# A change to a kernel

A Trainium2 kernel in raw Bass. Each change is traced through the code before it is run; then its result is given, and at the end why.

## The inputs

From the reference program:

~~~python
kernel_name = 'mk_adaln_ffn_d1_seqx_r4_36aad2'
~~~

The reference program's inputs, by name, type and shape:

~~~text
x: float32 [32, 64, 512]
itok_B_1_198: int32 [32]
L0_cond_weights: float32 [200, 64, 64]
L0_ffn_gate_W_packed: int32 [4096, 256]
L0_ffn_gate_scales: float32 [4096, 16]
L0_ffn_up_W_packed: int32 [4096, 256]
L0_ffn_up_scales: float32 [4096, 16]
L0_ffn_down_W_packed: int32 [512, 2048]
L0_ffn_down_scales: float32 [512, 128]
~~~

## The kernel

This version passes the check below. Parts that the changes do not touch are left out, as marked.

~~~python
from contextlib import ExitStack
import concourse.bass as bass
from concourse import mybir
F32 = mybir.dt.float32
F16 = mybir.dt.float16
I32 = mybir.dt.int32
U16 = mybir.dt.uint16
U32 = mybir.dt.uint32
ALU = mybir.AluOpType
ACT = mybir.ActivationFunctionType
AX = mybir.AxisListType
P = 128
G = 4
R = 32
N = 512
# ... lines 16 to 21 left out
EXP_BITS = 0x7F800000
CODE_MASK = 0x8E00
CODE_EXP = 14
GATE, UP, DOWN = range(3)
# ... lines 26 to 29 left out
X, V, Z = range(3)
BANK_OF = {1: V, 6: V, 7: V, 4: V, 2: X, 5: Z, 3: Z}
OPENS = (1, 2, 5)
C22, C11, C21, C12 = range(4)
QUAD_BANK = {C11: X, C21: V, C12: Z, C22: X}
# ... lines 35 to 38 left out
FIRST_ORDER = ((GATE, C11), "tile 0", (GATE, C21), "tile 1", (UP, C11), "turn", (UP, C21), "spread", (GATE, C12),
               (GATE, C22), (UP, C12), (UP, C22))
SECOND_ORDER = (0, 1, (GATE, C11), (GATE, C21), 2, (UP, C11), 3, (UP, C21), 4, (GATE, C12), 5, (GATE, C22), 6,
                (UP, C12), 7, (UP, C22))
PRODUCT = {key: n for n, key in enumerate(k for k in UNIT_ORDER if type(k) is tuple)}
FIRST_PRODUCT = {key: n for n, key in enumerate(k for k in FIRST_ORDER if type(k) is tuple)}
SUM = {key: n for n, key in enumerate((C11, C22, C12))}
COPY = {key: n for n, key in enumerate((1, 6, 7))}
KEPT_AT = {1: 0, 6: 1, 7: 2}
QUAD_AT = {C11: 0, C12: 1, C22: 2}
QUAD = {key: n for n, key in enumerate((C11, C22, C21, C12))}
FIRST_QUAD = {key: n for n, key in enumerate((C11, C21, C12, C22))}
# ... lines 51 to 56 stand in the diff
    SAMPLES, _, D = cond_w.shape
    MLP = gate_q.shape[0]
    TOK = B * D
    TT = TOK // P
    KC = H // P
    PAIRS = MLP // (2 * P)
    UNITS = 2 * PAIRS
    HP = R // 2
    SCALES = MLP * H // R // P
    LOADS = 2 * G
    assert C == 64 and D == 64 and TT == 2 * TILES and KC == 4 and H == N
    ctx = ExitStack()
    with ctx:
        def sb(name, shape, dt):
            return ctx.enter_context(nc.sbuf_tensor(name, shape, dt))
        def sem(name):
            return ctx.enter_context(nc.semaphore(name))
        acc = sb("acc", [P, TT, H], F32)
        hidden = sb("hidden", [P, 2, OPERANDS, 2, 2, N], F16)
        w_hi = sb("w_hi", [P, 2, 2, OPERANDS, 2, P], F16)
        w_lo = sb("w_lo", [P, 2, 2, OPERANDS, 2, P], F16)
        w_down = sb("w_down", [P, 2, 3, 2, H], F16)
        split = sb("split", [P, 2, 2, QUADS, N], F16)
        packed = sb("packed", [P, 3, N], I32)
        scales = sb("scales", [P, 3, 32], F32)
        scale_now = sb("scale_now", [P, 3, 32], F32)
        shifted = sb("shifted", [P, 2, N], I32)
# ... lines 84 to 89 left out
        h_full = sb("h_full", [P, KC, 2 * N], F32)
        w_max = sb("w_max", [P, 3], F32)
        w_top = sb("w_top", [P, 3], F32)
        w_factor = sb("w_factor", [P, 3], F32)
        h_max = sb("h_max", [P, 2, TILES // 2 + 1], F32)
        h_most = sb("h_most", [P, 2], F32)
        behind = sb("behind", [P, P], I32)
        identity = sb("identity", [P, P], F32)
        ones = sb("ones", [3, P], F32)
        w_largest = sb("w_largest", [3, 1], F32)
        w_diagonal = sb("w_diagonal", [3, 3], F32)
        h_largest = sb("h_largest", [1, 2], F32)
        h_top = sb("h_top", [P, 2], F32)
# ... lines 103 to 106 left out
        down_unit = sb("down_unit", [P, 2], F32)
# ... lines 108 to 110 left out
        who_first = sb("who_first", [1, B], I32)
        held_first = sb("held_first", [1, B], I32)
        held_full = sb("held_full", [1, B], F32)
        chan = sb("chan", [P, TT], I32)
        row = sb("row", [P, TT], U32)
        bank = ctx.enter_context(nc.psum_tensor("bank", [P, 8, N], F32))
        all_scales = hidden[:, 1].rearrange("p o s k t -> p (o s k t)")[:, 0:2 * 3 * (SCALES + 1)].bitcast(
            F32).rearrange("p (k s) -> p k s", k=3)
        mix = split[:, 0, 1].rearrange("p q t -> p (q t)").bitcast(F32).rearrange("p (t d) -> p t d", d=D)
        raw = [h_full, hidden[:, 1, T4:].rearrange("p o s k t -> p (o s k t)").bitcast(F32).rearrange(
# ... lines 121 to 126 stand in the diff
        def both_banks(n):
            return bank[:, 2 * BANK_OF[n]:2 * BANK_OF[n] + 2, :]
        def quad_bank(kind, q):
            return bank[:, 2 * QUAD_BANK[q] + kind, :]
        def half_bank(n, b):
            return bank[:, 2 * n + b, :].rearrange("p (k i d) -> p k i d", k=KC, i=2)
        def down_bank(k):
            return bank[:, 6 + k % 2, :]
        x_loaded = [sem(f"x_loaded{k}") for k in range(TT // 2)]
        who_first_loaded = sem("who_first_loaded")
        who_first_held = sem("who_first_held")
        chan_made = sem("chan_made")
        who_held = sem("who_held")
        who_spread = sem("who_spread")
        row_made = sem("row_made")
        scales_loaded = [sem(f"scales_loaded{k}") for k in range(3)]
        least_set = sem("least_set")
        w_max_done = sem("w_max_done")
        behind_made = sem("behind_made")
        identity_made = sem("identity_made")
        w_max_turned = sem("w_max_turned")
        w_largest_done = sem("w_largest_done")
        w_diagonal_done = sem("w_diagonal_done")
        w_top_done = sem("w_top_done")
        w_power_done = sem("w_power_done")
        w_factor_done = sem("w_factor_done")
        h_ready = sem("h_ready")
        h_full_done = sem("h_full_done")
# ... lines 155 to 159 left out
        h_power_done = sem("h_power_done")
# ... lines 161 to 169 left out
        mix_gathered = [sem(f"mix_gathered{k}") for k in range(TT)]
# ... lines 171 to 182 left out
        tile_done = sem("tile_done")
# ... lines 184 to 189 left out
        acc_done = sem("acc_done")
        stored = sem("stored")
        x_tok = x.rearrange("(t b) c h -> t (b c) h", b=2)
        out_tok = out.rearrange("(t b) c h -> t (b c) h", b=2)
# ... lines 194 to 211 left out
        def col(i, kind, c):
            return w_col[:, piece(i, kind, c) % 4, :]
# ... lines 214 to 220 left out
        def operand_half(j, lo, which):
            if which == B12:
                return spare[(2 if j else 0) if not lo else (0 if j else 1)]
            return hidden[:, j, which, lo]
        def load_x(engine, k):
            tiles = slice(k * 2, k * 2 + 2)
            engine.dma_start(acc[:, tiles, :], x_tok[tiles].rearrange("t p h -> p t h")).then_inc(x_loaded[k], 16)
        def load_packed(engine, i, kind):
            words, scale = ((gate_q, gate_s), (up_q, up_s), (down_q, down_s))[kind]
            run = 2 if kind == DOWN else KC
            for g in range(G):
                to = slice(g * R, (g + 1) * R)
# ... lines 233 to 235 left out
                else:
                    w_from = words[i * 2 * P:(i + 1) * 2 * P, g * KC * HP:(g + 1) * KC * HP]
                    s_from = scale[i * 2 * P:(i + 1) * 2 * P, g * KC:(g + 1) * KC]
                engine.dma_start(packed[to, kind, :].rearrange("r (b w) -> r b w", w=run * HP),
                                 w_from.rearrange("(b r) w -> r b w", r=R)).then_inc(packed_loaded[kind], 16)
                engine.dma_start(scales[to, kind, :].rearrange("r (b k) -> r b k", k=run),
                                 s_from.rearrange("(b r) k -> r b k", r=R)).then_inc(packed_loaded[kind], 16)
# ... lines 243 to 250 left out
        def _(sp):
            sp.dma_start(who_first[:, :], itok.rearrange("(o b) -> o b", o=1)).then_inc(who_first_loaded, 16)
            def load(i, kind):
                if i:
                    sp.wait_ge(shift_done, 6 * (i - 1) + 2 * kind + 2)
                    sp.wait_ge(scale_done, 3 * (i - 1) + kind + 1)
                load_packed(nc.sync, i, kind)
            def load_scales(kind):
                sp.dma_start(all_scales[:, kind, 0:SCALES],
                             (gate_s, up_s, down_s)[kind].rearrange("(p n) k -> p (n k)", p=P)
                             ).then_inc(scales_loaded[kind], 16)
            load_x(nc.sync, 2)
# ... lines 263 to 272 stand in the diff
            load_packed(nc.sync, 0, UP)
            for k in (5, 6, 7):
                load_x(nc.sync, k)
            load_packed(nc.sync, 0, DOWN)
# ... lines 277 to 286 stand in the diff
                nc.gpsimd.iota(chan[b * C:(b + 1) * C, :], [[0, TT]], base=0,
# ... lines 288 to 294 stand in the diff
                    in_=cond_w.rearrange("s c d -> (s c) d"),
                    in_offset=bass.IndirectOffsetOnAxis(ap=row[:, t:t + 1], axis=0)
                ).then_inc(gathered, 16)
            def scale(i, kind, c):
                pool.wait_ge(codes_done, 3 * i + kind + 1)
                pool.wait_ge(scale_done, 3 * i + kind + 1)
                if piece(i, kind, c) >= 2:
                    pool.wait_ge(w_col_done, piece(i, kind, c) - 1)
                nc.gpsimd.tensor_tensor(
                    w_row[:, c, :].rearrange("p (b i t) -> p t b i", t=2, i=HP),
                    codes[:, :, c * 256:(c + 1) * 256].bitcast(F16).rearrange("p t (b i) -> p t b i", i=HP),
                    scale_now[:, kind, c * 16:(c + 1) * 16].unsqueeze(1).unsqueeze(3).to_broadcast([P, 2, 16, HP]),
                    ALU.mult).then_inc(w_row_done, 1)
            def sums(i, kind):
                a1, a2 = (col(i, kind, c).rearrange("p (a k r) -> p k a r", k=KC, r=R) for c in range(2))
                s = [w_sum[:, n].rearrange("p k (a r) -> p k a r", r=R) for n in range(4)]
                done = 4 * (2 * (i - 1) + kind)
                pool.wait_ge(w_col_done, piece(i, kind, 1) + 1)
                if done:
                    pool.wait_ge(w_hi_done, half(i, GATE, 3) if kind == UP else half(i - 1, UP, 3))
                    pool.wait_ge(w_lo_done, half(i, GATE, 3) if kind == UP else half(i - 1, UP, 3))
                nc.gpsimd.tensor_tensor(s[0], a2[:, 0:2], a2[:, 2:4], ALU.add).then_inc(w_sum_done, 1)
                nc.gpsimd.tensor_tensor(s[2], a1[:, 0:2], a2[:, 0:2], ALU.subtract).then_inc(w_sum_done, 1)
                pool.wait_ge(w_sum_done, done + 1)
# ... lines 319 to 332 stand in the diff
                        lo[:, FIRST21:FIRST22 + 1].rearrange("p o k (a r) -> p (o k) a r", r=R), a2,
                        hi[:, FIRST21:FIRST22 + 1].rearrange("p o k (a r) -> p (o k) a r", r=R),
                        ALU.subtract).then_inc(w_lo_done, 1)
                    return
                pool.wait_ge(w_hi_done, half(i, kind, 3))
                pool.wait_ge(w_sum_done, 4 * (2 * (i - 1) + kind) + 4)
                nc.gpsimd.tensor_tensor(lo[:, S1:S4 + 1], w_sum[:, :], hi[:, S1:S4 + 1],
                                        ALU.subtract).then_inc(w_lo_done, 1)
                nc.gpsimd.tensor_tensor(
                    lo[:, A22].rearrange("p k (a r) -> p k a r", r=R), a2[:, 2:4],
                    hi[:, A22].rearrange("p k (a r) -> p k a r", r=R), ALU.subtract).then_inc(w_lo_done, 1)
            def down_lo(i, c):
                pool.wait_ge(w_hi_done, half(i, DOWN, c + 1))
                nc.gpsimd.tensor_tensor(
                    w_down[:, i % 2, 1, :, c * 256:(c + 1) * 256].rearrange("p k (b r) -> p k b r", r=R),
                    col(i, DOWN, c).rearrange("p (b k r) -> p k b r", k=2, r=R),
                    w_down[:, i % 2, 0, :, c * 256:(c + 1) * 256].rearrange("p k (b r) -> p k b r", r=R),
                    ALU.subtract).then_inc(w_lo_done, 1)
            def hidden_lo(j, which):
                pool.wait_ge(h_hi_done[j], operand(which))
                if j and which == B12:
                    pool.wait_ge(product_done, products_before(1))
                nc.gpsimd.tensor_tensor(operand_half(j, 1, which), scaled_of(j, which), operand_half(j, 0, which),
                                        ALU.subtract).then_inc(h_lo_done[j], 1)
# ... lines 357 to 364 stand in the diff
                    scale(0, DOWN, 0)
                    scale(0, DOWN, 1)
                    hidden_lo(0, B12)
                    hidden_lo(0, B22)
                    scale(1, GATE, 0)
                    scale(1, GATE, 1)
                    down_lo(0, 0)
                    down_lo(0, 1)
                elif u == 1:
                    sums(1, GATE)
                    hidden_lo(1, B12)
                    hidden_lo(1, B22)
                    hidden_lo(0, T1)
# ... lines 378 to 386 stand in the diff
                    scale(1, DOWN, 1)
                    down_lo(1, 0)
                    down_lo(1, 1)
                elif i < PAIRS and u % 2 == 0:
                    scale(i, GATE, 0)
                    scale(i, GATE, 1)
                    if u == 2:
                        for which in (T1, T2, T3, T4):
# ... lines 395 to 407 stand in the diff
                    down_lo(i, 0)
                    down_lo(i, 1)
        @block.scalar
        def _(act):
            def keep_half(j, n, b):
                act.wait_ge(h_ready, TILES * j + 2 * n + b + 1)
                t = 2 * n if j else H_ORDER[2 * n]
                nc.scalar.activation(
                    raw[j][:, :, t * P:(t + 2) * P].rearrange("p k (i b d) -> p k i b d", i=2, b=2)[:, :, :, b],
                    half_bank(n, b), ACT.Copy).then_inc(h_full_done, 1)
# ... lines 418 to 430 left out
            def weights_hi(i, kind, stage):
                hi = w_hi[:, i % 2, kind]
                if stage == 3:
                    act.wait_ge(w_sum_done, 4 * (2 * (i - 1) + kind) + 4)
                    nc.scalar.activation(hi[:, S1:S4 + 1], w_sum[:, :], ACT.Copy).then_inc(w_hi_done, 1)
                    return
                act.wait_ge(w_col_done, piece(i, kind, stage - 1) + 1)
                if i >= 2:
                    act.wait_ge(product_done, products_before(2 * (i - 1)))
                a = col(i, kind, stage - 1).rearrange("p (a k r) -> p k a r", k=KC, r=R)
                if stage == 1 or i == 0:
                    first_block = A11 if stage == 1 else FIRST21
                    nc.scalar.activation(hi[:, first_block:first_block + 2].rearrange("p o k (a r) -> p (o k) a r", r=R), a,
                                         ACT.Copy).then_inc(w_hi_done, 1)
                else:
                    nc.scalar.activation(hi[:, A22].rearrange("p k (a r) -> p k a r", r=R), a[:, 2:4],
                                         ACT.Copy).then_inc(w_hi_done, 1)
            def down_hi(i, c):
                act.wait_ge(w_col_done, piece(i, DOWN, c) + 1)
                if i >= 2:
                    act.wait_ge(tile_done, TILES * 2 * (i - 1))
                to = (slice(None), i % 2, 0, slice(None), slice(c * 256, (c + 1) * 256))
                nc.scalar.activation(
                    w_down[to].rearrange("p k (b r) -> p k b r", r=R),
                    col(i, DOWN, c).rearrange("p (b k r) -> p k b r", k=2, r=R), ACT.Copy).then_inc(w_hi_done, 1)
                act.wait_ge(w_hi_done, half(i, DOWN, c + 1))
                nc.scalar.activation(w_down[:, i % 2, 2, :, c * 256:(c + 1) * 256], w_down[to], ACT.Copy,
# ... lines 458 to 462 left out
            def gelu(u, q):
                unit = gate_unit[:, u % 2:u % 2 + 1]
                if u < 2 or q == C21:
# ... lines 466 to 468 left out
                    to = first[:, :] if q == C21 else part[:, GATE, QUAD_AT[q], :]
                    nc.scalar.activation(to, quad_bank(GATE, q), ACT.Gelu_apprx_tanh, scale=unit).then_inc(gelu_done, 1)
# ... lines 471 to 474 left out
            def inter_hi(u, q):
                act.wait_ge(inter_done, quad(u, q))
                if u >= 2:
                    act.wait_ge(tile_done, TILES * (u - 1))
                source = first[:, :] if q == C21 else part[:, GATE, QUAD_AT[q], :]
                nc.scalar.activation(split[:, 0, u % 2, q, :], source, ACT.Copy,
# ... lines 481 to 492 left out
            weights_hi(0, GATE, 1)
            keep_half(0, 3, 0)
            keep_half(0, 3, 1)
            weights_hi(0, GATE, 2)
# ... lines 497 to 503 left out
            weights_hi(0, UP, 1)
            weights_hi(0, UP, 2)
# ... lines 506 to 526 left out
            weights_hi(1, GATE, 1)
            weights_hi(1, GATE, 2)
# ... lines 529 to 535 left out
            weights_hi(1, GATE, 3)
# ... lines 537 to 540 left out
            weights_hi(1, UP, 1)
            inter_hi(1, C21)
            weights_hi(1, UP, 2)
            gelu(1, C12)
            weights_hi(1, UP, 3)
# ... lines 546 to 548 left out
            for u in range(2, UNITS):
                i = u // 2 + 1
                more = i < PAIRS
                even = u % 2 == 0
# ... lines 553 to 558 left out
                if u == 3:
                    weights_hi(i, GATE, 3)
                if more and not even:
                    weights_hi(i, UP, 1)
                if u > 2:
                    keep_product(u, 6)
                inter_hi(u, C11)
                if u == 2:
                    down_hi(1, 1)
                if more and not even:
                    weights_hi(i, UP, 2)
                keep_product(u, 7)
# ... lines 571 to 579 stand in the diff
                    hidden_hi(1, T3)
# ... lines 581 to 595 stand in the diff
        def _(dve):
            nc.vector.memset(ones[:, :], 1.0).then_inc(identity_made, 1)
            dve.wait_ge(who_first_loaded, 16)
            nc.vector.tensor_scalar(held_first[:, :], who_first[:, :], 0.0, float(SAMPLES - 1), ALU.max,
                                    ALU.min).then_inc(who_first_held, 1)
            nc.vector.tensor_scalar(held_full[:, :], who_first[:, :], 0.0, float(SAMPLES - 1), ALU.max,
                                    ALU.min).then_inc(who_held, 1)
            dve.wait_ge(chan_made, 2)
            dve.wait_ge(who_spread, 1)
            for b in range(2):
                side = slice(b * C, (b + 1) * C)
                nc.vector.scalar_tensor_tensor(row[side, :], held_ps[side, :].rearrange("p (t b) -> p b t", b=2)[:, b],
                                               float(C), chan[side, :], ALU.mult, ALU.add).then_inc(row_made, 1)
            nc.vector.memset(all_scales[:, :, SCALES:], LEAST).then_inc(least_set, 1)
            nc.vector.memset(h_max[:, :, TILES // 2:], LEAST).then_inc(least_set, 1)
            dve.wait_ge(behind_made, 1)
            nc.vector.tensor_scalar(identity[:, :], behind[:, :], 0.0, None, ALU.is_equal).then_inc(identity_made, 1)
            def shift(i, kind, t):
                dve.wait_ge(packed_loaded[kind], (i + 1) * (16 * LOADS))
                if i or kind:
                    dve.wait_ge(codes_done, 3 * i + kind)
                source = packed[:, kind, :]
                if kind != DOWN:
                    source = source.rearrange("p (a c w) -> p c a w", a=G, c=2)
                    to = shifted[:, t, :].rearrange("p (c a w) -> p c a w", a=G, c=2)
                else:
                    to = shifted[:, t, :]
                nc.vector.tensor_scalar(to, source, 28 - 4 * t, 3, ALU.logical_shift_left,
                                        ALU.arith_shift_right).then_inc(shift_done, 1)
# ... lines 625 to 631 left out
            def scale_units(i, kind):
                source = scales[:, kind, :]
                if kind != DOWN:
                    source = source.rearrange("p (a c k) -> p c a k", a=G, c=2)
                    to = scale_now[:, kind, :].rearrange("p (c a k) -> p c a k", a=G, c=2)
                else:
                    to = scale_now[:, kind, :]
                nc.vector.tensor_scalar(to, source, w_factor[:, kind:kind + 1], None, ALU.mult).then_inc(scale_done, 1)
            def scale(i, kind, c):
                dve.wait_ge(codes_done, 3 * i + kind + 1)
                dve.wait_ge(scale_done, 3 * i + kind + 1)
                nc.vector.tensor_tensor(
# ... lines 644 to 646 left out
                    ALU.mult).then_inc(w_row_done, 1)
            def turn(i, kind, c):
                n = piece(i, kind, c)
                dve.wait_ge(w_row_done, n + 1)
                if kind == DOWN:
                    dve.wait_ge(w_lo_done, half(i, GATE, last_stage(i)))
                elif kind == UP and i:
                    dve.wait_ge(w_lo_done, half(i - 1, DOWN, c + 1))
                elif i:
                    dve.wait_ge(w_lo_done, half(i - 1, UP, last_stage(i - 1)))
                if kind == DOWN:
                    source, to = w_row[:, c, :], w_col[:, n % 4, :]
                else:
                    source = w_row[:, c, :].rearrange("p (a r k) -> p a k r", k=KC, r=R)
                    to = w_col[:, n % 4, :].rearrange("p (a k r) -> p a k r", k=KC, r=R)
                nc.vector.transpose(to, source).then_inc(w_col_done, 1)
            def largest_h(j, k):
                dve.wait_ge(h_full_done, TILES * j + 2 * k + 2)
                t = 2 * k if j else H_ORDER[2 * k]
                nc.vector.tensor_reduce(h_max[:, j, k:k + 1], raw[j][:, :, t * P:(t + 2) * P],
                                        AX.XY, ALU.max, apply_absolute_value=True).then_inc(h_max_done, 1)
            def most_h(j):
                dve.wait_ge(h_max_done, TILES // 2 * (j + 1))
                nc.vector.tensor_reduce(h_most[:, j:j + 1], h_max[:, j, :], AX.X, ALU.max).then_inc(h_most_done, 1)
# ... lines 671 to 678 stand in the diff
                nc.vector.tensor_scalar(to.bitcast(I32), top.bitcast(I32), -1.0,
                                        float((254 + exp) << 23), ALU.mult, ALU.add).then_inc(done, 1)
# ... lines 681 to 687 stand in the diff
                nc.vector.tensor_scalar(h_square[:, one], h_top[:, one], h_top[:, one],
                                        2.0 ** -(INTER_EXP + DOWN_EXP), ALU.mult, ALU.mult).then_inc(h_square_done, 1)
                dve.wait_ge(h_factor_done, j + 1)
                nc.vector.scalar_tensor_tensor(
                    inter_unit[:, one], h_factor[:, one],
                    LO_UP * 2.0 ** (INTER_EXP - 2 * (H_EXP + W_EXP) - CODE_EXP), w_factor[:, 0:1], ALU.mult, ALU.mult)
                nc.vector.tensor_scalar(h_negative[:, one], h_factor[:, one], -1.0, None, ALU.mult).then_inc(h_negative_done, 1)
                dve.wait_ge(h_square_done, j + 1)
                nc.vector.tensor_tensor(down_unit[:, one], h_square[:, one], w_product[:, :],
                                        ALU.mult).then_inc(units_ready, 1)
            def difference_of(j, which):
                one = slice(j, j + 1)
                b11, b12, b21, b22 = (raw_of(j, b) for b in (B11, B12, B21, B22))
                t1, t2, t3, t4 = (difference(t) for t in (T1, T2, T3, T4))
                if which == T1:
# ... lines 703 to 706 left out
                    nc.vector.scalar_tensor_tensor(t1, b11, h_negative[:, one], b12, ALU.mult, ALU.add).then_inc(t_done[j], 1)
                elif which == T2:
                    dve.wait_ge(t_done[j], 1)
                    nc.vector.tensor_tensor(t2, b22, t1, ALU.subtract).then_inc(t_done[j], 1)
                elif which == T3:
                    dve.wait_ge(t_done[j], 2)
                    nc.vector.scalar_tensor_tensor(t3, b11, h_negative[:, one], t2, ALU.mult, ALU.add).then_inc(t_done[j], 1)
                else:
                    dve.wait_ge(t_done[j], 2)
                    nc.vector.scalar_tensor_tensor(t4, b21, h_factor[:, one], t2, ALU.mult, ALU.subtract).then_inc(t_done[j], 1)
            def hidden_lo(j, which):
                dve.wait_ge(h_hi_done[j], operand(which))
                nc.vector.scalar_tensor_tensor(
                    operand_half(j, 1, which), raw_of(j, which), h_factor[:, j:j + 1], operand_half(j, 0, which),
                    ALU.mult, ALU.subtract).then_inc(h_early_lo_done[j], 1)
            def sum_of(u, q):
# ... lines 723 to 726 left out
                nc.vector.tensor_tensor(whole, both_banks(n), whole, ALU.add).then_inc(sum_done, 1)
            def inter(u, q):
# ... lines 729 to 737 left out
                nc.vector.scalar_tensor_tensor(gate, gate, unit, up, ALU.mult, ALU.mult).then_inc(inter_done, 1)
            def inter_lo(u, q):
                dve.wait_ge(inter_hi_done, quad(u, q))
                source = first[:, :] if q == C21 else part[:, GATE, QUAD_AT[q], :]
                nc.vector.scalar_tensor_tensor(split[:, 1, u % 2, q, :], split[:, 0, u % 2, q, :], -LO_UP, source,
                                               ALU.mult, ALU.add).then_inc(inter_lo_done, 1)
            def add_down(u, k):
                dve.wait_ge(tile_done, TILES * u + k + 1)
                tile = acc[:, u % 2 * TILES + k, :]
                nc.vector.scalar_tensor_tensor(tile, down_bank(k), down_unit[:, u % 2:u % 2 + 1], tile,
                                               ALU.mult, ALU.add).then_inc(acc_done, 1)
            dve.wait_ge(least_set, 2)
            for kind in (GATE, UP, DOWN):
                dve.wait_ge(scales_loaded[kind], 16)
# ... lines 752 to 772 stand in the diff
            turn(0, GATE, 0)
            largest_h(0, 2)
            largest_h(0, 3)
            most_h(0)
            scale(0, GATE, 1)
            turn(0, GATE, 1)
            h_across(0)
            shift(0, UP, 0)
            shift(0, UP, 1)
            h_units(0)
# ... lines 783 to 787 left out
            turn(0, UP, 0)
            scale(0, UP, 1)
            turn(0, UP, 1)
            largest_h(1, 0)
            shift(0, DOWN, 0)
            shift(0, DOWN, 1)
            mask(0, DOWN)
            scale_units(0, DOWN)
            largest_h(1, 1)
            shift(1, GATE, 0)
            shift(1, GATE, 1)
            largest_h(1, 2)
            turn(0, DOWN, 0)
            turn(0, DOWN, 1)
            mask(1, GATE)
            scale_units(1, GATE)
            largest_h(1, 3)
# ... lines 805 to 813 left out
            turn(1, GATE, 0)
            turn(1, GATE, 1)
# ... lines 816 to 821 left out
            add_down(0, 0)
            shift(1, UP, 0)
            add_down(0, 1)
            shift(1, UP, 1)
            mask(1, UP)
            scale_units(1, UP)
            add_down(0, 2)
            difference_of(0, T3)
            inter(1, C11)
            add_down(0, 3)
            inter_lo(1, C11)
            difference_of(0, T4)
            turn(1, UP, 0)
            inter(1, C21)
            add_down(0, 4)
            inter_lo(1, C21)
            add_down(0, 5)
            turn(1, UP, 1)
            shift(1, DOWN, 0)
            shift(1, DOWN, 1)
            mask(1, DOWN)
            scale_units(1, DOWN)
            add_down(0, 6)
# ... lines 845 to 847 left out
            add_down(0, 7)
            inter(1, C22)
            inter_lo(1, C22)
            for u in range(2, UNITS):
                i = u // 2 + 1
                more = i < PAIRS
                even = u % 2 == 0
                add_down(u - 1, 0)
                if u == 2:
                    difference_of(1, T2)
                if more and even:
                    shift(i, GATE, 0)
                elif more:
                    turn(i, UP, 0)
                if u == 2:
                    turn(1, DOWN, 0)
                sum_of(u, C11)
                add_down(u - 1, 1)
                if u == 2:
                    turn(1, DOWN, 1)
                if more and even:
                    shift(i, GATE, 1)
# ... lines 870 to 872 left out
                if more and even:
                    mask(i, GATE)
                    scale_units(i, GATE)
                elif more:
                    turn(i, UP, 1)
                add_down(u - 1, 2)
                inter_lo(u, C11)
                if u == 2:
                    difference_of(1, T4)
                if more and even:
                    shift(i, UP, 0)
                elif more:
                    shift(i, DOWN, 0)
                    shift(i, DOWN, 1)
                add_down(u - 1, 3)
                if more and not even:
# ... lines 889 to 910 stand in the diff
                inter(u, C12)
                if more and not even:
# ... lines 913 to 925 stand in the diff
                                 stop=True).then_inc(done, 1)
            def hidden_tile(j, n, t, i):
                for kc in range(KC):
                    if j == 1 and n == 1 and i == 0 and kc == 2:
                        spread(h_largest[:, 0:1], 1, h_largest_done, 1, h_top_done)
                    for b in range(2):
                        side, tile = slice(b * C, (b + 1) * C), j * TILES + t + i
                        made = nc.tensor.matmul(
                            half_bank(n, b)[:, kc, i],
                            acc[side, tile, :].rearrange("p (m k) -> p k m", k=KC)[:, kc],
                            mix[side, tile, :], start=True, stop=True)
                        if kc == KC - 1 and i == 1:
                            made.then_inc(h_ready, 1)
            def second_tile(n, i):
                pe.wait_ge(h_full_done, 2 * n + 2)
                pe.wait_ge(x_loaded[TILES // 2 + n], 16)
                pe.wait_ge(mix_gathered[TILES + 2 * n + i], 16)
                hidden_tile(1, n, 2 * n, i)
            def thrice(ps, terms, opens):
                for n, (a_hi, a_lo, b_hi, b_lo, b_hi_for_lo) in enumerate(terms):
                    nc.tensor.matmul(ps, a_hi, b_hi, start=(opens and n == 0), stop=False, skip_group_check=True)
                    nc.tensor.matmul(ps, a_hi, b_lo, start=False, stop=False, skip_group_check=True)
                    made = nc.tensor.matmul(ps, a_lo, b_hi_for_lo, start=False, stop=(n == len(terms) - 1),
                                            skip_group_check=True)
                return made
            def multiply(u, kind, n):
# ... lines 952 to 955 left out
                elif n in (2, 5) and u == 2:
                    pe.wait_ge(gelu_done if kind == GATE else inter_done, quad(1, C22 if n == 2 else C12))
                elif n in (2, 5):
                    pe.wait_ge(sum_done, summed(u - 1, C11 if n == 2 else C12))
                elif n in (6, 7, 4):
# ... lines 961 to 967 left out
                thrice(product_bank(kind, n),
                       [(w_hi[:, i % 2, kind, a, kc], w_lo[:, i % 2, kind, a, kc],
                         hidden[:, j, b, 0, kc], hidden[:, j, b, 1, kc], hidden[:, j, b, 0, kc])
                        for kc in range(2)], n in OPENS).then_inc(product_done, 1)
            def multiply_first(j, kind, q):
                if j == 0 and q != C22:
                    pe.wait_ge(h_full_done, TILES + 2 * QUAD_BANK[q] + kind + 1)
# ... lines 975 to 984 left out
                thrice(quad_bank(kind, q),
                       [(w_hi[:, 0, kind, a, kc], w_lo[:, 0, kind, a, kc], operand_half(j, 0, b)[:, kc],
                         operand_half(j, 1, b)[:, kc], operand_half(j, 0, b)[:, kc])
                        for a, b in TERMS[q] for kc in range(2)], True).then_inc(product_done, 1)
            def down(u, k):
                i = u // 2
                if u % 2 == 0 and k == 0:
                    pe.wait_ge(w_lo_done, half(i, DOWN, 2))
                    pe.wait_ge(w_small_done, 2 * i + 2)
                quads = (C11, C21) if k < 4 else (C12, C22)
                if k % 4 == 0:
                    for q in quads:
                        pe.wait_ge(inter_lo_done, quad(u, q))
                if u == 0 and k < 2:
                    pe.wait_ge(h_power_done, 2)
# ... lines 1000 to 1027 stand in the diff
            turn_max(h_most[:, 0:1], 1, h_most_done, 1, h_most_turned)
            second_tile(1, 0)
            second_tile(1, 1)
            second_tile(2, 0)
            second_tile(2, 1)
            for what in FIRST_ORDER:
                if type(what) is tuple:
                    multiply_first(0, *what)
                elif what == "turn":
                    pe.wait_ge(h_full_done, 2 * TILES)
                    turn_max(h_most[:, 1:2], 1, h_most_done, 2, h_most_turned)
                elif what == "spread":
                    spread(h_largest[:, 1:2], 1, h_largest_done, 2, h_top_done)
                else:
                    pe.wait_ge(h_power_done, 1)
# ... lines 1043 to 1048 left out
            for u in range(2, UNITS):
# ... lines 1050 to 1054 left out
            for k in range(TILES):
                down(UNITS - 1, k)
# ... lines 1057 to 1067 left out
        args.append(nc.dram_tensor(name, a.shape, mybir.dt.from_np(a.dtype), kind="ExternalInput").ap())
# ... lines 1069 to 1071 left out
~~~

## The check

Each version is built for the chip and then run in the instruction-level simulator with its race detector on. The run must end, and the outputs must be finite and agree with the reference within bounds. A version can fail by a data race, a semaphore race, a deadlock, NaN or inf, wrong values, a read of memory that it has not written, or a refusal by the build. The simulator fills memory that was never written with NaN and refuses most reads of bytes that still belong to an earlier tile.

## Change 1, to the kernel above

~~~diff
--- before.py
+++ after.py
@@ -51,6 +51,7 @@
 SPLIT = {key: n for n, key in enumerate((B11, B21, B12, B22, T1, T2, T3, T4))}
 LATE = {key: n for n, key in enumerate((B12, B22, T1, T2, T3, T4))}
 H_ORDER = (4, 5, 0, 1, 6, 7, 2, 3)
+HALVES = (slice(0, 256), slice(256, 512))
 DIRECT, PRODUCTS, SUMS, QUADS, TILES, OPERANDS = 8, 14, 3, 4, 8, 7
 def build(nc, x, itok, cond_w, gate_q, gate_s, up_q, up_s, down_q, down_s, out):
     B, C, H = x.shape
@@ -121,6 +122,7 @@
             "p (k t) -> p k t", k=KC)]
         spare = [part[:, UP, n, :].bitcast(F16).rearrange("p (k t) -> p k t", k=2) for n in range(3)]
         rows_ps, all_ps = bank[:, 7, 0:P], bank[:, 7, P:P + 3]
+        w_rows_ps, w_all_ps = bank[:, 0, 0:P], bank[:, 0, P:P + 3]
         held_ps = bank[:, 7, 2 * P:2 * P + B]
         def product_bank(kind, n):
             return bank[:, 2 * BANK_OF[n] + kind, :]
@@ -263,10 +265,11 @@
             sp.wait_ge(who_first_held, 1)
             for b in (8, 10):
                 load_mix(sp, nc.sync, b)
+            load_x(nc.sync, 0)
             load_scales(GATE)
             load_scales(UP)
+            load_x(nc.sync, 3)
             load_scales(DOWN)
-            load_x(nc.sync, 3)
             load_x(nc.sync, 1)
             load_packed(nc.sync, 0, GATE)
             load_x(nc.sync, 4)
@@ -277,10 +280,13 @@
             for i in range(1, PAIRS):
                 for kind in (GATE, UP, DOWN):
                     load(i, kind)
-            for t in range(TT):
+            for t in range(TT - 1):
                 sp.wait_ge(acc_done, TILES * (UNITS - 2) + t + 1)
                 sp.dma_start(out_tok[t], acc[:, t, :]).then_inc(stored, 16)
-            sp.wait_ge(stored, 16 * TT)
+            for n, half_of in enumerate(HALVES):
+                sp.wait_ge(acc_done, TILES * UNITS + n)
+                sp.dma_start(out_tok[TT - 1][:, half_of], acc[:, TT - 1, half_of]).then_inc(stored, 16)
+            sp.wait_ge(stored, 16 * (TT + 1))
         @block.gpsimd
         def _(pool):
             for b in range(2):
@@ -288,7 +294,6 @@
                                channel_multiplier=1).then_inc(chan_made, 1)
             pool.wait_ge(chan_made, 2)
             nc.gpsimd.iota(behind[:, :], [[1, P]], base=0, channel_multiplier=-1).then_inc(behind_made, 1)
-            load_x(nc.gpsimd, 0)
             def gather(t, gathered):
                 pool.indirect_dma_start(
                     out=mix[:, t, :], out_offset=None,
@@ -319,14 +324,17 @@
                 nc.gpsimd.tensor_tensor(s[1], s[0], a1[:, 0:2], ALU.subtract).then_inc(w_sum_done, 1)
                 pool.wait_ge(w_sum_done, done + 3)
                 nc.gpsimd.tensor_tensor(s[3], a1[:, 2:4], s[1], ALU.subtract).then_inc(w_sum_done, 1)
-            def weights_lo(i, kind):
+            def first_lo(i, kind):
                 hi, lo = w_hi[:, i % 2, kind], w_lo[:, i % 2, kind]
-                a1, a2 = (col(i, kind, c).rearrange("p (a k r) -> p k a r", k=KC, r=R) for c in range(2))
+                a1 = col(i, kind, 0).rearrange("p (a k r) -> p k a r", k=KC, r=R)
                 pool.wait_ge(w_hi_done, half(i, kind, 1))
                 nc.gpsimd.tensor_tensor(
                     lo[:, A11:A12 + 1].rearrange("p o k (a r) -> p (o k) a r", r=R), a1,
                     hi[:, A11:A12 + 1].rearrange("p o k (a r) -> p (o k) a r", r=R),
                     ALU.subtract).then_inc(w_lo_done, 1)
+            def weights_lo(i, kind):
+                hi, lo = w_hi[:, i % 2, kind], w_lo[:, i % 2, kind]
+                a2 = col(i, kind, 1).rearrange("p (a k r) -> p k a r", k=KC, r=R)
                 if i == 0:
                     pool.wait_ge(w_hi_done, half(i, kind, 2))
                     nc.gpsimd.tensor_tensor(
@@ -357,8 +365,9 @@
             pool.wait_ge(row_made, 2)
             for t in (0, 1, 2, 3) + tuple(range(TILES, TT)):
                 gather(t, mix_gathered[t])
-            weights_lo(0, GATE)
-            weights_lo(0, UP)
+            for kind in (GATE, UP):
+                first_lo(0, kind)
+                weights_lo(0, kind)
             for u in range(UNITS):
                 i = u // 2 + 1
                 if u == 0:
@@ -378,9 +387,11 @@
                     hidden_lo(0, T2)
                     scale(1, UP, 0)
                     scale(1, UP, 1)
+                    first_lo(1, GATE)
                     weights_lo(1, GATE)
                     hidden_lo(0, T3)
                     hidden_lo(0, T4)
+                    first_lo(1, UP)
                     sums(1, UP)
                     weights_lo(1, UP)
                     scale(1, DOWN, 0)
@@ -395,13 +406,16 @@
                             hidden_lo(1, which)
                     sums(i, GATE)
                     if u > 2:
+                        first_lo(i, GATE)
                         weights_lo(i, GATE)
                     scale(i, UP, 0)
                     scale(i, UP, 1)
                     if u == 2:
+                        first_lo(i, GATE)
                         weights_lo(i, GATE)
                 elif i < PAIRS:
                     sums(i, UP)
+                    first_lo(i, UP)
                     weights_lo(i, UP)
                     scale(i, DOWN, 0)
                     scale(i, DOWN, 1)
@@ -571,9 +585,9 @@
                 if u == 2:
                     hidden_hi(1, T1)
                     hidden_hi(1, T2)
-                if more and even:
+                if more and even and u > 2:
                     weights_hi(i, GATE, 1)
-                elif more:
+                elif more and not even:
                     weights_hi(i, UP, 3)
                 gelu(u, C22)
                 if u == 2:
@@ -581,15 +595,19 @@
                     hidden_hi(1, T4)
                 inter_hi(u, C22)
                 gelu(u, C21)
-                if more and even:
+                if u == 2:
+                    weights_hi(i, GATE, 1)
+                elif more and even:
                     weights_hi(i, GATE, 2)
                 elif more:
                     down_hi(i, 0)
                 inter_hi(u, C21)
                 gelu(u, C12)
-                if more and even and u > 2:
+                if u == 2:
+                    weights_hi(i, GATE, 2)
+                elif more and even:
                     weights_hi(i, GATE, 3)
-                elif more and not even:
+                elif more:
                     down_hi(i, 1)
                 inter_hi(u, C12)
         @block.vector
@@ -671,8 +689,8 @@
             def h_across(j):
                 dve.wait_ge(h_most_turned, j + 1)
                 nc.vector.tensor_reduce(h_largest[:, j:j + 1], rows_ps[0:1], AX.X, ALU.max).then_inc(h_largest_done, 1)
-            def power(top, n, done, count):
-                nc.vector.tensor_scalar(top.bitcast(I32), all_ps[:, 0:n].bitcast(I32), EXP_BITS, None,
+            def power(top, spread_ps, done, count):
+                nc.vector.tensor_scalar(top.bitcast(I32), spread_ps.bitcast(I32), EXP_BITS, None,
                                         ALU.bitwise_and).then_inc(done, 1)
                 dve.wait_ge(done, count)
             def inverse(to, top, exp, done):
@@ -681,7 +699,7 @@
             def h_units(j):
                 one = slice(j, j + 1)
                 dve.wait_ge(h_top_done, j + 1)
-                power(h_top[:, one], 1, h_power_done, j + 1)
+                power(h_top[:, one], all_ps[:, 0:1], h_power_done, j + 1)
                 inverse(h_factor[:, one], h_top[:, one], H_EXP, h_factor_done)
                 nc.vector.tensor_scalar(gate_unit[:, one], h_top[:, one], w_top[:, 0:1], 2.0 ** -(H_EXP + W_EXP),
                                         ALU.mult, ALU.mult)
@@ -752,21 +770,21 @@
                 nc.vector.tensor_reduce(w_max[:, kind:kind + 1], all_scales[:, kind, :], AX.X, ALU.max,
                                         apply_absolute_value=True).then_inc(w_max_done, 1)
             largest_h(0, 0)
+            largest_h(0, 1)
             dve.wait_ge(w_max_turned, 1)
-            nc.vector.tensor_reduce(w_largest[:, :], rows_ps[0:3], AX.X, ALU.max).then_inc(w_largest_done, 1)
+            nc.vector.tensor_reduce(w_largest[:, :], w_rows_ps[0:3], AX.X, ALU.max).then_inc(w_largest_done, 1)
             dve.wait_ge(w_largest_done, 1)
             nc.vector.tensor_scalar(w_diagonal[:, :], identity[0:3, 0:3], w_largest[:, :], None,
                                     ALU.mult).then_inc(w_diagonal_done, 1)
-            largest_h(0, 1)
+            shift(0, GATE, 0)
+            shift(0, GATE, 1)
             dve.wait_ge(w_top_done, 1)
-            power(w_top[:, :], 3, w_power_done, 1)
+            power(w_top[:, :], w_all_ps, w_power_done, 1)
             for kind, exp in ((GATE, W_EXP), (UP, W_EXP), (DOWN, DOWN_EXP)):
                 inverse(w_factor[:, kind:kind + 1], w_top[:, kind:kind + 1], exp + CODE_EXP, w_factor_done)
             nc.vector.tensor_scalar(w_product[:, :], w_top[:, 0:1], w_top[:, 1:2], w_top[:, 2:3],
                                     ALU.mult, ALU.mult)
             dve.wait_ge(w_factor_done, 3)
-            shift(0, GATE, 0)
-            shift(0, GATE, 1)
             mask(0, GATE)
             scale_units(0, GATE)
             scale(0, GATE, 0)
@@ -889,22 +907,30 @@
                     mask(i, DOWN)
                     scale_units(i, DOWN)
                 sum_of(u, C22)
-                if more and even:
+                if more and even and u > 2:
                     turn(i, GATE, 0)
                 add_down(u - 1, 4)
+                if u == 2:
+                    add_down(u - 1, 5)
                 inter(u, C22)
-                if more and even:
+                if u == 2:
+                    turn(i, GATE, 0)
+                elif more and even:
                     turn(i, GATE, 1)
                 inter_lo(u, C22)
                 inter(u, C21)
-                add_down(u - 1, 5)
+                add_down(u - 1, 6 if u == 2 else 5)
                 if more and not even:
                     turn(i, DOWN, 0)
                 inter_lo(u, C21)
-                if more and even:
+                if more and even and u > 2:
                     shift(i, UP, 1)
                 sum_of(u, C12)
-                add_down(u - 1, 6)
+                if u == 2:
+                    turn(i, GATE, 1)
+                    shift(i, UP, 1)
+                else:
+                    add_down(u - 1, 6)
                 if more and even:
                     mask(i, UP)
                     scale_units(i, UP)
@@ -913,13 +939,18 @@
                     turn(i, DOWN, 1)
                 add_down(u - 1, 7)
                 inter_lo(u, C12)
-            for k in range(TILES):
+            for k in range(TILES - 1):
                 add_down(UNITS - 1, k)
+            for n, half_of in enumerate(HALVES):
+                dve.wait_ge(tile_done, TILES * UNITS + n)
+                last = acc[:, TT - 1, half_of]
+                nc.vector.scalar_tensor_tensor(last, down_bank(TILES - 1)[:, half_of], down_unit[:, 1:2], last,
+                                               ALU.mult, ALU.add).then_inc(acc_done, 1)
         @block.tensor
         def _(pe):
-            def turn_max(maxima, n, made, count, turned):
+            def turn_max(maxima, n, made, count, turned, to=rows_ps):
                 pe.wait_ge(made, count)
-                nc.tensor.matmul(rows_ps[0:n], maxima, identity[:, :], start=True, stop=True).then_inc(turned, 1)
+                nc.tensor.matmul(to[0:n], maxima, identity[:, :], start=True, stop=True).then_inc(turned, 1)
             def spread(top, n, made, count, done, to=None):
                 pe.wait_ge(made, count)
                 nc.tensor.matmul(all_ps[:, 0:n] if to is None else to, ones[0:n, :], top, start=True,
@@ -1000,28 +1031,30 @@
                 if TILES * u + k >= 2:
                     pe.wait_ge(acc_done, TILES * u + k - 1)
                 tokens = slice(k % 4 * P, (k % 4 + 1) * P)
-                thrice(down_bank(k),
-                       [(split[:, 0, u % 2, q, tokens], split[:, 1, u % 2, q, tokens],
-                         w_down[:, i % 2, 0, c], w_down[:, i % 2, 1, c], w_down[:, i % 2, 2, c])
-                        for c, q in enumerate(quads)], True).then_inc(tile_done, 1)
+                for part_of in HALVES if u == UNITS - 1 and k == TILES - 1 else (slice(0, D),):
+                    thrice(down_bank(k)[:, part_of],
+                           [(split[:, 0, u % 2, q, tokens], split[:, 1, u % 2, q, tokens],
+                             w_down[:, i % 2, 0, c, part_of], w_down[:, i % 2, 1, c, part_of],
+                             w_down[:, i % 2, 2, c, part_of])
+                            for c, q in enumerate(quads)], True).then_inc(tile_done, 1)
             pe.wait_ge(identity_made, 1)
             spread(held_full[:, :], 1, who_held, 1, who_spread, held_ps)
             pe.wait_ge(identity_made, 2)
             for n in range(TILES // 2):
                 for i in range(2):
                     t = H_ORDER[2 * n] + i
-                    if n == 2 and i == 0:
-                        turn_max(w_max[:, :], 3, w_max_done, 3, w_max_turned)
-                    if n == 2 and i == 1:
-                        spread(w_diagonal[:, :], 3, w_diagonal_done, 1, w_top_done)
+                    if n == 3 and i == 0:
+                        pe.wait_ge(h_full_done, 2)
+                        turn_max(w_max[:, :], 3, w_max_done, 3, w_max_turned, w_rows_ps)
+                    if n == 3 and i == 1:
+                        spread(w_diagonal[:, :], 3, w_diagonal_done, 1, w_top_done, w_all_ps)
                     pe.wait_ge(x_loaded[t // 2], 16)
                     if t < 4:
                         pe.wait_ge(mix_gathered[t], 16)
                     else:
                         pe.wait_ge(mix_loaded[t - 4], 16 * 2)
-                    if n == 3:
-                        pe.wait_ge(w_power_done, 1)
                     hidden_tile(0, n, H_ORDER[2 * n], i)
+            pe.wait_ge(w_power_done, 1)
             second_tile(0, 0)
             second_tile(0, 1)
             pe.wait_ge(h_full_done, TILES)
~~~

### Trace

1. Hunks, in order.
 - `HALVES` added: two 256-wide slices.
 - `w_rows_ps, w_all_ps` added in bank 0.
 - SP: `load_x(nc.sync, 0)` arrives from the gpsimd queue, and `load_x(nc.sync, 3)` moves before `load_scales(DOWN)`.
 - SP tail: token tile TT-1 is stored as two halves, and `stored` is awaited to 16*(TT+1).
 - Pool: `weights_lo` is split into `first_lo` and `weights_lo`.
 - ACT, u == 2: `weights_hi(i, GATE, 1/2)` moves later.
 - DVE: `power` takes the PSUM source; `largest_h(0, 1)` and `shift(0, GATE, *)` are reordered; the u == 2 turns and `add_down` calls are reordered; the last `add_down` becomes two halves.
 - PE: `turn_max` and `spread` for the scales go to bank 0 at n == 3; `down` loops over column slices.

2. Bank 0 reuse. `half_bank(0, 0)` is bank 0, written by `hidden_tile(0, 0, ...)`. Does ACT still read it when the new transpose lands? PE has `pe.wait_ge(h_full_done, 2)` before `turn_max(..., w_rows_ps)`. From `largest_h`, which waits 2*k+2, values 1 and 2 are the two halves of n = 0. So both reads of banks 0 and 1 are over. `w_rows_ps` is bank[:,0,0:128] and `w_all_ps` is 128:131.

3. DVE reads `w_rows_ps[0:3]` after `w_max_turned`, and PE's `spread` into the same bank waits `w_diagonal_done`, which follows that reduce through `w_largest_done`. `power` reads `w_all_ps` after `w_top_done`. The next PE write to bank 0 is `second_tile(0, 0)`, behind the new `pe.wait_ge(w_power_done, 1)`. Bank 0 is closed by that wait.

4. Startup ordering: can PE and DVE block each other? DVE runs `largest_h(0, 0)`, then `largest_h(0, 1)` (h_full_done 4, from n = 0 and 1), then waits `w_max_turned`. PE reaches n == 3 after n = 0, 1, 2 and needs `w_max_done` 3, raised earlier on DVE. Then `shift(0, GATE, 0)` waits for packed GATE, whose SP load hangs only on `who_first_held` among the printed waits. No cycle appears there. Dropping the n == 3 wait on `w_power_done` is right for banks 6 and 7, since the scale results no longer sit in bank 7.

5. `load_x(nc.sync, 0)` increments the same `x_loaded[0]` by 16, one DMA per semaphore; PE waits 16. Only the issuing queue changes.

6. Pool split: `first_lo` keeps its wait `w_hi_done >= half(i, kind, 1)` and its own a1; each `weights_lo` call has a `first_lo` before it. For (1, UP), `first_lo` now precedes `sums`, but `w_lo_done` still counts first, second, third in order. `sums(1, UP)` waits on GATE stage 3, which is before both. The counts hold.

7. u == 2 reorder, i = 2. ACT: `inter_hi(C22)`, `gelu(C21)`, `weights_hi(2, GATE, 1)`, `inter_hi(C21)`, `gelu(C12)`, `weights_hi(2, GATE, 2)`. DVE: `inter(C22)`, `turn(GATE, 0)`, `inter_lo(C22)`, `inter(C21)`, `add_down(1, 6)`, `inter_lo(C21)`, `sum_of(C12)`, `turn(GATE, 1)`. Stage 1 needs turn 0, which needs only `gelu(C22)`, already issued on ACT; stage 2 needs turn 1, which follows `sum_of(C12)`, and that does not need stage 2. The `add_down` order stays 4, 5, 6, 7 with one each. Whether down(1, 6) on PE precedes everything DVE needs there depends on left-out lines; no printed line shows a cycle.

8. Tail counts. `tile_done` gets one increment per `down`, except the last, which gets two: first half brings TILES*UNITS, second TILES*UNITS+1. DVE waits TILES*UNITS + n for n = 0, 1: exact. `acc_done` after k = 0..6 is TILES*UNITS-1, then TILES*UNITS and +1; SP waits TILES*UNITS + n. Stores: 15 + 2 = 17 = TT+1 with TT = 16. All agree.

9. Tail bank. Half 0 is bank 7 columns 0:256, half 1 columns 256:512. `start=True` of half 1 clears bits for the whole bank, but the Trainium skill (PSUM) says bits only, not data, and half 0's sum is finished. Yet DVE may read half 0 once `tile_done` is TILES*UNITS while PE writes half 1 in the same bank and quadrants. The same page says such accesses collide whichever columns they touch. No printed wait holds PE's second half behind DVE or DVE's first half behind PE's second. The bytes are disjoint, so whether a detector counts this depends on its granularity. It is a possible fault, in the last tile only, and timing decides whether the two actually meet.

10. The other branch of `down`: `for part_of in HALVES if u == UNITS - 1 and k == TILES - 1 else (slice(0, D),)`. What is D? `SAMPLES, _, D = cond_w.shape`, and `assert C == 64 and D == 64 ... and H == N`. So D is 64, not the output width. The old code used `down_bank(k)`, 512 columns, with `w_down[:, i % 2, 0, c]`, 512 columns (H).

11. First trip, u = 0, k = 0: matmuls write bank[:, 6, 0:64] from `w_down[..., 0:64]`. Shapes agree (64 against 64), so nothing rejects it. `tile_done` becomes 1. `add_down(0, 0)` then does `acc tile = down_bank(0) * down_unit + tile` over all 512 columns. Columns 64..511 of bank 6 hold whatever earlier PE work left.

12. Is that memory never written? `half_bank(3, b)` is banks 6 and 7, with KC*2*64 = 512 columns, filled by `hidden_tile(0, 3, ...)`. So it holds finite old hidden values (bank 7 partly overwritten by the maxima). Those writes precede on PE and are covered by the `tile_done` wait, so there is neither NaN nor an unordered write. The first-matmul clear leaves data in place, as noted for PSUM above.

13. Middle trip, u = 2, k = 3: bank 7, again 64 columns; columns 64..511 are stale again. Last trip, u = UNITS-1, k = 7: both halves, 512 columns, correct. So every down-projection but one lacks 448 of 512 output columns and adds stale values times `down_unit` instead. `acc` then goes to `out`, so 7/8 of the columns lose nearly the whole FFN contribution.

14. Ranking. The 64-column down projection is certain on every schedule and spoils the output with finite numbers. The same-bank overlap at the tail touches disjoint columns and is only possible. The forecast is a run that ends with values off from the reference; a bank-conflict report is the lesser chance.

Verdict before the run: it gives wrong values (chance of passing: 3 in 100).

### Result

The version failed with a data race.

~~~text
PsumBankConflict: PSUM bank conflict (core 0): DVE READ(bank) and the earlier PE WRITE(bank) both use PSUM bank 7, partitions 0-31, and nothing orders them: the earlier instruction is PE instruction #4389 and engine DVE is only synchronized with PE instructions through #4383.
Prior Instruction I-10792 :  PE Matmult out=[dt.float32@bank_set+3840:[[4096, 128], [1, 256]]] in=[dt.float16@w_down_set+5888:[[6144, 128], [1, 256]], dt.float16@split_set+6528:[[8192, 128], [1, 128]]] start_tensor_calc=False stop_tensor_calc=True tile_size=(128, 128) tile_position=(0, 0)  update:S[tile_done]++1
Current Instruction I-5354 : DVE TensorScalarPtr wait:S[tile_done]>=256 out=[dt.float32@acc_set+7680:[[8192, 128], [1, 256]]] in=[dt.float32@bank_set+3584:[[4096, 128], [1, 256]], dt.float32@down_unit_set+1:[[2, 128], [1, 1]], dt.float32@acc_set+7680:[[8192, 128], [1, 256]]] op0=AluOpType.mult reverse0=False op1=AluOpType.add reverse1=False apply_transpose=False is_tensor_scalar_addr=False is_scalar_tensor_tensor=True is_tensor_tensor_scan=False negate_second_output=False  update:S[acc_done]++1
~~~

## Trying a fix

Step 9 found it. DVE's half 0 (`bank_set+3584`, `tile_done` >= 256) is synchronized through PE #4383; #4389 (`+3840`) ends half 1 in bank 7. Half 1 needs another bank, free after `add_down(UNITS - 1, 6)`. Steps 10 to 13's `slice(0, D)` needs H too.

~~~diff
--- before.py
+++ after.py
@@ -945,5 +945,5 @@
                 dve.wait_ge(tile_done, TILES * UNITS + n)
                 last = acc[:, TT - 1, half_of]
-                nc.vector.scalar_tensor_tensor(last, down_bank(TILES - 1)[:, half_of], down_unit[:, 1:2], last,
+                nc.vector.scalar_tensor_tensor(last, down_bank(TILES - 1 + n)[:, half_of], down_unit[:, 1:2], last,
                                                ALU.mult, ALU.add).then_inc(acc_done, 1)
         @block.tensor
@@ -1032,6 +1032,9 @@
                     pe.wait_ge(acc_done, TILES * u + k - 1)
                 tokens = slice(k % 4 * P, (k % 4 + 1) * P)
-                for part_of in HALVES if u == UNITS - 1 and k == TILES - 1 else (slice(0, D),):
-                    thrice(down_bank(k)[:, part_of],
+                parts = HALVES if u == UNITS - 1 and k == TILES - 1 else (slice(0, H),)
+                for n, part_of in enumerate(parts):
+                    if n:
+                        pe.wait_ge(acc_done, TILES * UNITS - 1)
+                    thrice(down_bank(k + n)[:, part_of],
                            [(split[:, 0, u % 2, q, tokens], split[:, 1, u % 2, q, tokens],
                              w_down[:, i % 2, 0, c, part_of], w_down[:, i % 2, 1, c, part_of],
~~~

Half 1 now goes to bank 6 after `acc_done` reaches `TILES * UNITS - 1`, when DVE has read tile 6 there; DVE reads half 0 in bank 7 meanwhile. That addition needs only tile 6's `tile_done`, so no cycle forms, and no increment is added. Width H restores all 512 columns. The remaining risk is a value fault or an ordering fault in left-out lines that the race hid; a pass is likely. Chance of passing: 90 in 100.

The patched version passed the check.

The pass confirms that DVE's half 0 read and PE's half 1 write no longer meet unordered. The patch cures the fault: the halves lie in banks 7 and 6, and half 1 may still run beside half 0's addition. It gives up half 1's start before tile 6's addition. The try's "Half 1 needs another bank" is too strict: half 1 could also have stayed in bank 7 behind a wait for half 0's addition. A bank outside 6 and 7 would likely spare the wait for tile 6, but whether one is free then rests partly on lines left out. `slice(0, H)` was not tested alone; nothing was run on a chip.

## Why change 1 failed

The rule that decides is in the message: accesses of two engines to one bank and 32-partition quadrant need an order, whatever the columns. Before the change, one `tile_done` followed all six matmuls, and the bank's next writer waited on `acc_done`.

A chip would likely be harmed (not run): the PSUM page measures `PSUM_COLLISION` for overlapping TensorE writes and VectorE reads at disjoint columns, and half 1 followed half 0 at once.

The trace in hindsight. Step 9 reached the right pair and cited the right rule, then let it go: "whether a detector counts this depends on its granularity" and "timing decides". The detector asks whether a wait orders the two accesses, so the missing wait made the report certain. Step 14 then ranked it below the column fault as "only possible". A bank conflict is reported at the access, while output values are compared after the run ends; the check's list names a data race, and the result files this PSUM bank conflict under it.

The fault of steps 10 to 13 is real on the printed lines: `(slice(0, D),)` with `D == 64` leaves out 448 of 512 columns. The race masked it, and no run shows its wrong values. The patched version mends it with `slice(0, H)`.

Step 7's "needs only `gelu(C22)`" is too narrow, since the printed `turn` also waits on `w_row_done` and `w_lo_done`; the result does not turn on it.

To carry over. When one PSUM accumulation is split into column pieces with a semaphore step each, check that a reader released by the first piece is either in another bank or quadrant than the matmuls of the next, or ordered with them by a wait. Count a missing wait there as a sure report, met before any comparison of outputs.
